# A change to a kernel

A Trainium2 kernel in raw Bass. Each change is traced through the code before it is run; then its result is given, and at the end why.

## The inputs

The reference program's inputs, by name, type and shape:

~~~text
x: float32 [128, 128, 128]
adj: float32 [128, 128, 128]
nodemask: float32 [128, 128]
L0_gnn_W1: float32 [5, 128, 256]
L0_gnn_b1: float32 [5, 256]
L0_gnn_W2: float32 [5, 256, 128]
L0_gnn_b2: float32 [5, 128]
L0_gnn_fusion_w: float32 [5]
L0_ffn_Wg: float32 [8, 128]
L0_ffn_bg: float32 [8]
L0_ffn_W1: float32 [8, 512, 128]
L0_ffn_b1: float32 [8, 512]
L0_ffn_W2: float32 [8, 128, 512]
L0_ffn_b2: float32 [8, 128]
L1_gnn_W: float32 [128, 128]
L1_gnn_b: float32 [128]
L1_ffn_sW1: float32 [128, 128]
L1_ffn_sb1: float32 [128]
L1_ffn_sW2: float32 [128, 128]
L1_ffn_sb2: float32 [128]
L1_ffn_sW3: float32 [128, 128]
L1_ffn_sb3: float32 [128]
L1_ffn_eW1: float32 [4, 128, 128]
L1_ffn_eb1: float32 [4, 128]
L1_ffn_eW2: float32 [4, 128, 64]
L1_ffn_eb2: float32 [4, 64]
L1_ffn_eW3: float32 [4, 64, 128]
L1_ffn_eb3: float32 [4, 128]
L1_ffn_gW: float32 [128, 4]
L1_ffn_gb: float32 [4]
~~~

## The kernel

This version passes the check below. Parts that the changes do not touch are left out, as marked.

~~~python
import numpy as np
import concourse.bass as bass
from concourse import mybir
from contextlib import ExitStack
F32 = mybir.dt.float32
F16 = mybir.dt.float16
F32R = mybir.dt.float32r
I32 = mybir.dt.int32
U16 = mybir.dt.uint16
ALU = mybir.AluOpType
ACT = mybir.ActivationFunctionType
AX = mybir.AxisListType
P = 128
B = 128
N = P
D = P
R = 4
# ... lines 18 to 28 left out
E0 = 8
# ... lines 30 to 32 left out
NT = (2 * B * N + E0 * (TILE - 1)) // TILE
NTP = NT
TB = 8
MB = B // TB
# ... lines 37 to 46 left out
def consts():
    i = np.arange(P)
    ident = np.eye(P, dtype=np.float32)
# ... lines 50 to 54 left out
    before = (i[:, None] < i[None, :]).astype(np.float32)
    b8 = (np.arange(E0)[None, :] < np.arange(E0)[:, None]).astype(np.float32)
    cf = np.concatenate([
# ... lines 58 to 60 left out
        np.broadcast_to(np.arange(P, dtype=np.float32), (P, P)),
        i[:, None].astype(np.float32),
        np.broadcast_to(np.arange(NTP, dtype=np.float32), (P, NTP)),
# ... lines 64 to 67 left out
    ], axis=1)
    ch = np.concatenate([
        before, np.ones((P, P), np.float32),
        np.broadcast_to(np.arange(P, dtype=np.float32), (P, P)),
        np.broadcast_to(np.arange(NCOL, dtype=np.float32), (P, NCOL)),
    ], axis=1).astype(np.float16)
# ... lines 74 to 79 left out
CF_C = CF_J + NTP
CF_Q = CF_C + B
CF_W = CF_Q + E0 + 2
CH_U, CH_1, CH_I, CH_H = 0, P, 2 * P, 3 * P
CH_W = 3 * P + NCOL
def build(nc, x_tok, x_grp, a_grp, w_grp, fus, wg, bg, w_exp, a_t, w_gcn, b_gcn, mask_t,
# ... lines 86 to 90 left out
    top = ExitStack()
    with top:
        def alloc(ctx, name, shape, dt=F32):
            return ctx.enter_context(nc.sbuf_tensor(name, shape, dt))
        def bank(ctx, name, shape, dt=F32):
            return ctx.enter_context(nc.psum_tensor(name, shape, dt))
        def sem(name):
            return top.enter_context(nc.semaphore(name))
# ... lines 99 to 123 left out
        xtok = alloc(top, "xtok", [P, B, D])
        cf = alloc(top, "cf", [P, CF_W])
        ch = alloc(top, "ch", [P, CH_W], F16)
        mhalf = alloc(top, "mhalf", [P, 2 * R])
        ident = cf[:, CF_ID:CF_ID + P]
        pos_i = alloc(top, "pos_i", [P, 2, B], I32)
        prob = alloc(top, "prob", [P, 2, B])
# ... lines 131 to 136 stand in the diff
        wall = alloc(top, "wall", [P, E0, EW])
        wgcn = alloc(top, "wgcn", [P, D])
        bgcn = alloc(top, "bgcn", [P, D])
        maskt = alloc(top, "maskt", [P, B])
        ws = alloc(top, "ws", [P, 3 * P])
        bs = alloc(top, "bs", [P, 2])
        w1 = alloc(top, "w1", [P, E1, P])
        w2 = alloc(top, "w2", [P, E1, P // 2])
        w3 = alloc(top, "w3", [P, 2, D])
        be = alloc(top, "be", [P, E1 + 2])
        vraw = alloc(top, "vraw", [KV, R, D])
        gws = alloc(top, "gws", [P, E1])
        gbs = alloc(top, "gbs", [P, E1])
        selraw = alloc(top, "selraw", [2 * R * E1, R, 2, P])
        lc_loaded = sem("l_consts_loaded")
        NC = 13
# ... lines 153 to 159 stand in the diff
        sel = alloc(early, "sel", [2 * GR, 2 * 32])
        wgt = alloc(early, "wgt", [P, E0])
        bgs = alloc(early, "bgs", [P, E0])
        an = [alloc(early, f"an{p}", [P, 2 * R, N]) for p in range(2)]
# ... lines 164 to 166 left out
        with ExitStack() as ctx:
            RG = 2 * R
            NB = B // RG
# ... lines 170 to 172 left out
            need = [max(min(t for t, (g, b) in enumerate(order)
                            if g == h and (b + 1) * R * GPT[g] >= min(B, RG * (i + 1)))
                        for h in range(len(GROUPS))) for i in range(NB)]
# ... lines 176 to 224 left out
            set_ = sem("g_set")
# ... lines 226 to 273 left out
            with nc.Block() as block:
                @block.sync
                def _(sp):
# ... lines 277 to 305 left out
                    sp.dma_start(cf[:, CF_ID:CF_ID + P], cf_d[:, CF_ID:CF_ID + P]).then_inc(id_loaded, 16)
                    sp.dma_start(fw[:, :], fus).then_inc(c_loaded, 16)
                    load(1)
                    sp.dma_start(cf[:, CF_ID + P:CF_W], cf_d[:, CF_ID + P:CF_W]).then_inc(rest_loaded, 16)
# ... lines 310 to 338 left out
                    for p in range(2):
                        sp.wait_ge(xln_stored[p], 8 * NB + 1)
# ... lines 341 to 343 left out
                def _(pool):
# ... lines 345 to 349 left out
                    def add(j):
# ... lines 351 to 384 left out
                    for k, m in ((1, 4), (2, 2)):
                        pool.wait_ge(deg_ready, NB + k)
                        nc.gpsimd.tensor_tensor(dsum[:, 0:m, :], dsum[:, 0:m, :], dsum[:, m:2 * m, :], ALU.add)\
                          .then_inc(deg_ready, 1)
                    pool.wait_ge(deg_ready, NB + 3)
                    nc.gpsimd.tensor_tensor(deg[:, :], dsum[:, 0, :], dsum[:, 1, :], ALU.add).then_inc(deg_ready, 1)
                    pool.wait_ge(deg_ready, NB + 4)
                @block.scalar
                def _(act):
                    for p in range(2):
                        act.sem_inc(rows_stored[p], 1)
                        act.sem_inc(xln_stored[p], 1)
# ... lines 397 to 440 left out
                def _(pe):
# ... lines 442 to 448 left out
                    pe.wait_ge(set_, 1)
# ... lines 450 to 522 left out
                def _(dve):
                    nc.vector.memset(ones[:, :], 1.0).then_inc(set_, 1)
                    dve.sem_inc(os_ready, 1)
                    def fusion():
# ... lines 527 to 529 left out
                        nc.vector.tensor_scalar(fe[:, :], fw[:, :], fm[:, 0:1], None, ALU.subtract).then_inc(fus_s, 1)
# ... lines 531 to 533 left out
                        nc.vector.reciprocal(fm[:, 2:3], fm[:, 1:2]).then_inc(fus_s, 1)
                        dve.wait_ge(fus_s, 4)
                        nc.vector.tensor_scalar(fw[:, :], fe[:, :], fm[:, 2:3], None, ALU.mult).then_inc(fus_s, 1)
# ... lines 537 to 542 left out
                    dve.sem_inc(lg_ready, 1)
# ... lines 544 to 549 left out
                    for t in TURNS:
# ... lines 551 to 559 left out
                        def step(ins):
                            ins.then_inc(tk, 1)
# ... lines 562 to 565 left out
                        if second:
                            if b % (NB // 2) == 0:
                                dve.wait_ge(x_loaded[b // (NB // 2)], 64)
# ... lines 569 to 591 left out
                        if middle:
                            dve.wait_ge(y_done, t)
                            nc.vector.tensor_tensor(ys[:, :, :], p_y[:, :, :],
                                                    dinv[(t - 1) % GA][:, :].unsqueeze(2).to_broadcast([P, R, D]),
                                                    ALU.mult).then_inc(ys_ready, 1)
# ... lines 597 to 614 left out
                        if middle:
# ... lines 616 to 620 left out
                            nc.vector.tensor_scalar(b2w[q][:, :], wj[q][:, GWID - D:GWID], wb[:, jw:jw + 1],
                                                    None, ALU.mult).then_inc(b2_s, 1)
                        if first:
# ... lines 624 to 631 left out
                            nc.vector.scalar_tensor_tensor(xsb[p][:, :], st[p][:, :, 1], -1.0, dsc[p][:, :],
                                                           ALU.mult, ALU.mult).then_inc(xsb_ready, 1)
                            dve.sem_inc(dinv_s, 1)
                        if back:
                            dve.wait_ge(z_done, t - 1)
                            nc.vector.tensor_tensor(zs[:, :, :], p_z[:, :, :],
                                                    dinv[(t - 2) % GA][:, :].unsqueeze(2).to_broadcast([P, R, D]),
                                                    ALU.mult).then_inc(zs_ready, 1)
# ... lines 640 to 658 left out
                        if back:
                            dve.wait_ge(o_done, t - 1)
                            dve.wait_ge(b2_s, t - 1)
                            for k in range(R):
                                last = nc.vector.scalar_tensor_tensor(os_[p][:, k, :], p_z[:, k, :],
                                                                      wdi[p][:, k:k + 1], b2w[p][:, :],
                                                                      ALU.mult, ALU.add)
                            last.then_inc(os_ready, 1)
                        if search:
                            after(8)
                            step(nc.vector.tensor_tensor(wd[:, :, :], wd[:, :, :], pri, ALU.mult))
                            nc.vector.tensor_tensor(dif[:, RG * c:RG * c + RG], tv[1][:, :], tv[0][:, :],
                                                    ALU.subtract)
                            after(9)
                            step(largest(tv[2], wd))
                        if logits:
                            dve.wait_ge(lg_done, c + 2)
                            dve.wait_ge(tk, TK * c + 8) if search else None
                            nc.vector.tensor_tensor(lt[:, :, :], p_lg.rearrange("p (b e) -> p b e", e=E0),
                                                    bgs[:, :].unsqueeze(1).to_broadcast([P, RG, E0]), ALU.add)\
                              .then_inc(lg_ready, 1)
                        if search:
                            after(10)
                            step(same(m1, wd, tv[2]))
                        if second:
                            dve.wait_ge(groot_done, b + 1)
                            nc.vector.scalar_tensor_tensor(gnb[u][:, :], gst[u][:, :, 1], -1.0, groot[u][:, :],
                                                           ALU.mult, ALU.mult).then_inc(gnb_ready, 1)
                        if search:
                            after(11)
                            step(nc.vector.tensor_tensor(mb[:, RG * c:RG * c + RG, :], m0, m1, ALU.add))
        early.close()
# ... lines 691 to 697 stand in the diff
            b8 = alloc(ctx, "b8", [P, E0, E0])
            base = alloc(ctx, "base", [P, E0])
            base4 = alloc(ctx, "base4", [P, E0], F16)
            end = alloc(ctx, "end", [P, E0])
            totx = alloc(ctx, "totx", [P, 2, 4 * E0], F16)
            bsel = alloc(ctx, "bsel", [P, E0])
            bq = alloc(ctx, "bq", [P, 1])
            win_i = alloc(ctx, "win_i", [P, MB], I32)
            neg_win = alloc(ctx, "neg_win", [P, MB])
            pos_f = alloc(ctx, "pos_f", [P, 2, B])
# ... lines 708 to 723 stand in the diff
            p_rows = [bank(ctx, f"p_rows{p}", [P, 512]) for p in range(2)]
            p_id = bank(ctx, "p_id", [P, 512])
            p_dis = bank(ctx, "p_dis", [P, 512])
            p_win = p_dis[:, 2 * P:2 * P + MB]
            s = sem("s_steps")
            exp_done = sem("s_exp_done")
            tot_done = sem("s_tot_done")
# ... lines 731 to 744 left out
            dis_turned = sem("s_dis_turned")
            deg_safe = sem("s_deg_safe")
            dis_done = sem("s_dis_done")
            with nc.Block() as block:
                @block.gpsimd
                def _(pool):
                    pool.wait_ge(deg_safe, 1)
                    nc.gpsimd.tensor_tensor(dis_g[:, :], deg[:, :], mhalf[:, 0:1].to_broadcast([P, N]), ALU.pow)\
                      .then_inc(dis_done, 1)
                    pool.wait_ge(dis_done, 1)
# ... lines 755 to 765 left out
                def _(act):
                    nc.scalar.activation(dif[:, :], dif[:, :], ACT.Exp).then_inc(exp_done, 1)
# ... lines 768 to 774 stand in the diff
                        nc.scalar.activation(gap[m % 2][:, :], ch[:, CH_H:CH_H + NCOL], ACT.Abs,
                                             bias=neg_win[:, m:m + 1]).then_inc(gap_ready, 1)
                    def hot(m):
                        act.wait_ge(gap_ready, m + 1)
                        last = nc.scalar.activation(oh[:, m, :], gap[m % 2][:, :], ACT.Relu, scale=-1.0, bias=1.0)
                        if m + 2 < MB:
# ... lines 781 to 788 left out
                    for m in range(MB):
# ... lines 790 to 794 left out
                        if m + AHEAD < MB:
                            hot(m + AHEAD)
                @block.tensor
                def _(pe):
# ... lines 799 to 803 left out
                    nc.tensor.matmul(p_cnt[:, 0:E0], ones16, totx[:, 0, 0:E0], start=True, stop=True)\
                      .then_inc(cnt_done, 1)
                    earlier = ch[:, CH_U:CH_U + P].rearrange("p (m t) -> p t m", t=TB)
                    for j in range(4):
                        for h in range(2):
                            last = nc.tensor.matmul(p_win[32 * j:32 * j + 32, :], totx[:, h, :], earlier[:, 2 * j + h, :],
                                                    start=(h == 0), stop=(h == 1))
                    last.then_inc(win_done, 1)
                    half = [slice(h * B // 2, (h + 1) * B // 2) for h in range(2)]
# ... lines 813 to 819 left out
                    for h in range(2):
                        nc.tensor.matmul(p_rank[h][:, :, :], ones16,
                                         base4[:, :].unsqueeze(1).to_broadcast([P, B // 2, E0]),
                                         start=False, stop=True).then_inc(rank_done, 1)
                    def place(m):
                        pe.wait_ge(rows_ready, m + 1)
                        nc.tensor.matmul(p_id[:, 0:NCOL], rows_[m % 2][:, :], oh[:, m, :],
# ... lines 827 to 846 stand in the diff
                    def step(ins):
# ... lines 848 to 857 stand in the diff
                            totx[:, h, 2 * E0 * h:2 * E0 * h + 2 * E0].rearrange("p (w e) -> p w e", e=E0),
                            p_tot[:, 0:E0].unsqueeze(1).to_broadcast([P, 2, E0]))
                    last.then_inc(tot_ready, 1)
                    nc.vector.tensor_tensor(tu[:, :, :], p_tot[:, 0:E0].unsqueeze(1).to_broadcast([P, B, E0]),
                                            ch[:, CH_U:CH_U + P].unsqueeze(2).to_broadcast([P, B, E0]), ALU.mult)\
                      .then_inc(tu_ready, 1)
                    dve.wait_ge(cnt_done, 1)
                    step(nc.vector.tensor_scalar(cnt_i[:, :], p_cnt[:, 0:E0], float(TILE - 1), None, ALU.add))
                    step(nc.vector.tensor_single_scalar(cnt_i[:, :], cnt_i[:, :], TILE.bit_length() - 1,
                                                        ALU.logical_shift_right))
                    step(nc.vector.tensor_copy(ntl[:, :], cnt_i[:, :]))
                    step(nc.vector.tensor_tensor(b8[:, :, :], ntl[:, :].unsqueeze(1).to_broadcast([P, E0, E0]),
                                                 cf[:, CF_B8:CF_B8 + E0 * E0].rearrange("p (a b) -> p a b", b=E0),
                                                 ALU.mult))
                    step(nc.vector.tensor_reduce(base[:, :], b8[:, :, :], AX.X, ALU.add))
                    nc.vector.tensor_scalar(base4[:, :], base[:, :], float(TILE // P), None, ALU.mult)\
                      .then_inc(base_ready, 1)
                    step(nc.vector.tensor_tensor(bsel[:, :], base[:, :], cf[:, CF_Q:CF_Q + E0], ALU.mult))
                    nc.vector.tensor_tensor(end[:, :], base[:, :], ntl[:, :], ALU.add)
                    step(nc.vector.tensor_reduce(bq[:, :], bsel[:, :], AX.X, ALU.add))
                    dve.wait_ge(win_done, 1)
                    step(nc.vector.tensor_scalar(win_i[:, :], p_win, bq[:, 0:1], cf[:, CF_Q + E0:CF_Q + E0 + 1],
                                                 ALU.add, ALU.add))
                    step(nc.vector.tensor_single_scalar(win_i[:, :], win_i[:, :], P.bit_length(),
# ... lines 882 to 888 stand in the diff
                            if k == 0:
                                dve.wait_ge(rank_done, h + 1)
                            last = nc.vector.tensor_tensor(wide[:, b, :], mask[k][:, b, :], p_rank[h][:, :, :], ALU.mult)
                        step(last)
                        step(nc.vector.tensor_reduce(pos_f[:, k, :], wide[:, :, :], AX.X, ALU.add))
                    step(nc.vector.tensor_copy(pos_i[:, :, :], pos_f[:, :, :]))
                    nc.vector.tensor_single_scalar(lo_i[:, :, :], pos_i[:, :, :], P - 1, ALU.bitwise_and)
                    step(nc.vector.tensor_scalar(par_i[:, :, :], pos_i[:, :, :], P.bit_length() - 1, 1,
                                                 ALU.logical_shift_right, ALU.bitwise_and))
# ... lines 898 to 924 stand in the diff
                            last = nc.vector.tensor_tensor(
                                lc[m % 2][:, k, :, :].rearrange("p t (a d) -> p t a d", d=2),
                                iota.unsqueeze(1).to_broadcast([P, TB, P // 2, 2]),
# ... lines 928 to 944 stand in the diff
                                                 ALU.add, ALU.max))
        lgp.close()
        with ExitStack() as ctx:
# ... lines 948 to 953 left out
            hr = [alloc(ctx, f"ehr{k}", [P, W]) for k in range(2)]
            hh = alloc(ctx, "ehh", [P, HC, W], F32R)
# ... lines 956 to 962 stand in the diff
            p_yo = bank(ctx, "p_eyo", [P, R, D])
            cols1 = lambda c: slice(c * P, (c + 1) * P)
            cols2 = lambda c: slice(H0 + c * D, H0 + (c + 1) * D)
# ... lines 966 to 972 stand in the diff
            h_done = sem("e_h_done")
            hr_ready = sem("e_hr_ready")
# ... lines 975 to 977 left out
            y_done = sem("e_y_done")
            yt_ready = sem("e_yt_ready")
# ... lines 980 to 985 stand in the diff
                    dst = y_d.rearrange("(t p) d -> p t d", p=P)
                    for j in range(NTP):
# ... lines 988 to 990 left out
                    for p in range(2):
                        sp.wait_ge(stored[p], 16 * ((NTP + 1 - p) // 2) + 1)
# ... lines 993 to 1005 stand in the diff
                    for j in range(2, NTP):
                        pool.wait_ge(x_done, j - 1)
# ... lines 1008 to 1098 left out
                def _(dve):
                    dve.sem_inc(stored[0], 1)
                    dve.sem_inc(stored[1], 1)
                    dve.sem_inc(hl_ready, 2)
                    def take(j, p, w, half, ready):
# ... lines 1104 to 1106 left out
                        nc.vector.tensor_tensor(wl[p][:, cols], w[:, cols], wh[p][:, cols].bitcast(F32),
                                                ALU.subtract).then_inc(ready, 1)
                    def of_tile(j):
                        e = dve.value_load(texp[0:1, bass.ds(j, 1)], min_val=0, max_val=E0 - 1)
                        return wall[:, bass.ds(e, 1), :].rearrange("p a w -> p (a w)")
# ... lines 1112 to 1114 left out
                    def x_lo(j, p):
                        dve.wait_ge(xh_ready, j + 1)
                        nc.vector.tensor_tensor(xl[p][:, :], p_x[:, :, :].rearrange("p r d -> p (r d)"),
                                                xh[p][:, :].bitcast(F32), ALU.subtract).then_inc(xl_ready, 1)
                    def h_lo(j, c):
                        dve.wait_ge(hh_ready, HC * j + c + 1)
                        nc.vector.tensor_tensor(hl[:, c, :], hr[c % 2][:, :], hh[:, c, :].bitcast(F32), ALU.subtract)\
                          .then_inc(hl_ready, 1)
                    def rows(j, p):
                        dve.wait_ge(y_done, j + 1)
                        nc.vector.tensor_scalar(yt[p][:, :], p_y[p][:, :], bc[p][:, HC:HC + 1], None,
                                                ALU.add).then_inc(yt_ready, 1)
                    def turn(i, p, after, before):
# ... lines 1128 to 1139 left out
                            x_lo(j + 1, q)
                        h_lo(j, 2)
# ... lines 1142 to 1151 stand in the diff
                    rows(NTP - 1, (NTP - 1) % 2)
        with ExitStack() as ctx:
            NB = B // R
# ... lines 1155 to 1157 left out
            cwd = alloc(ctx, "cwd", [2 * R * E1, R, P], F32R)
            wg1 = alloc(ctx, "wg1", [P, D])
# ... lines 1160 to 1166 stand in the diff
            rd = alloc(ctx, "rd", [P, R])
            nbm = alloc(ctx, "nbm", [P, R])
# ... lines 1169 to 1194 left out
            set_ = sem("l_set")
            v_s = sem("l_v_s")
            sum_done = sem("l_sum_done")
# ... lines 1198 to 1204 stand in the diff
            root_done = [sem(f"l_root_done{k}") for k in range(2)]
            nb_ready = [sem(f"l_nb_ready{k}") for k in range(2)]
# ... lines 1207 to 1223 left out
            exp_done = sem("l_exp_done")
# ... lines 1225 to 1236 left out
            with nc.Block() as block:
                @block.sync
                def _(sp):
                    def load(j, p):
                        sp.dma_start(at[p][:, :, :], a_t[:, bass.ds(R * j, R), :]).then_inc(a_loaded[p], 16)
                    def body(i, p, complete, norm, aggregate, hidden, finish):
# ... lines 1243 to 1247 left out
                        if finish:
                            sp.wait_ge(out_ready, j - 2)
                            sp.dma_start(out.rearrange("b n d -> n b d")[:, bass.ds(R * (j - 4), R), :],
                                         outx[p][:, :, :]).then_inc(stored[p], 16)
                    turns5(sp, NB, body)
                    for p in range(2):
                        sp.wait_ge(stored[p], 8 * NB + 1)
                @block.gpsimd
                def _(pool):
                    def rows(j, p, c, ks):
# ... lines 1258 to 1264 stand in the diff
                        nc.gpsimd.tensor_tensor(root[k][:, :], pre[k][:, :], mhalf[:, 0:R], ALU.pow)\
                          .then_inc(root_done[k], 1)
                    def body(i, p, complete, norm, aggregate, hidden, finish):
                        j = i + p
# ... lines 1269 to 1275 stand in the diff
                            rows(j + 1, q, 0, range(R))
                        if complete:
                            roots(j + 1, 0)
                        early = R // 2 if isinstance(j, int) and j <= 2 else R
                        if more:
                            rows(j + 1, q, 1, range(early))
                        if norm:
# ... lines 1283 to 1289 stand in the diff
                @block.scalar
                def _(act):
                    act.sem_inc(stored[0], 1)
                    act.sem_inc(stored[1], 1)
                    act.wait_ge(set_, 2)
# ... lines 1295 to 1297 left out
                    def normalise(b, k, scale):
                        act.wait_ge(nb_ready[k], b + 1)
                        act.sem_inc(passed, 1)
                        for r in range(R):
                            last = nc.scalar.activation(
                                xn[k][:, r, :], xtok[:, bass.ds(R * b + r, 1), :].rearrange("p a d -> p (a d)"),
                                ACT.Identity, scale=scale[:, r:r + 1], bias=nb[k][:, r:r + 1])
                        last.then_inc(xn_ready[k], 1)
                    def body(i, p, complete, norm, aggregate, hidden, finish):
# ... lines 1307 to 1322 left out
                        if aggregate:
                            act.wait_ge(hl_done, j - 1)
                            act.sem_inc(passed, 1)
# ... lines 1326 to 1335 left out
                        if hidden:
                            relu(c, 1, he[1][:, :], be[:, 1:2])
                            act.wait_ge(d_ready, 2 * j - 5)
                            nc.scalar.activation(sm[1][:, :, :], sm[1][:, :, :], ACT.Exp).then_inc(exp_done, 1)
                        if norm:
                            normalise(j - 1, 0, rd)
                        if hidden:
# ... lines 1343 to 1345 left out
                            nc.scalar.activation(sv[4][:, :], sv[4][:, :], ACT.Exp).then_inc(exp_done, 1)
# ... lines 1347 to 1352 left out
                def _(pe):
# ... lines 1354 to 1375 left out
                    def body(i, p, complete, norm, aggregate, hidden, finish):
# ... lines 1377 to 1410 left out
                        if finish:
                            pe.wait_ge(cw_ready, j - 3)
                            nc.tensor.transpose(p_ta[:, 0, :],
                                                cws[:, :, :, :].rearrange("p c r e -> p (c r e)").bitcast(F32),
                                                ident).then_inc(ct_done, 1)
# ... lines 1416 to 1445 left out
                    pe.wait_ge(set_, 5)
                    turns5(pe, NB, body)
                @block.vector
                def _(dve):
# ... lines 1450 to 1458 stand in the diff
                    nc.vector.tensor_copy(cwt[:, :], outx[1][0:KV, 0, :])
                    nc.vector.tensor_copy(cws[:, :, :, :].rearrange("p c r e -> p (c r e)"), outx[0][:, 0, :])\
                      .then_inc(set_, 1)
# ... lines 1462 to 1465 left out
                    nc.vector.tensor_tensor(dm[:, :], dis[:, :], maskt[:, :], ALU.mult)
                    nc.vector.tensor_copy(vout[:, :, :], vraw[:, :, :]).then_inc(v_s, 1)
                    dve.wait_ge(v_s, 2)
                    for a, b in ((32, 64), (96, 97)):
                        hi = vout[a:b, :, :].bitcast(F32)
                        nc.vector.tensor_tensor(vout[a:b, :, :], vraw[a:b, :, :], hi, ALU.subtract)\
                          .then_inc(set_, 1)
                    dve.wait_ge(sum_done, 1)
                    nc.vector.tensor_tensor(wg1[:, :], bgcn[:, :], p_out[:, 0, :], ALU.subtract).then_inc(v_s, 1)
                    dve.wait_ge(v_s, 3)
                    nc.vector.scalar_tensor_tensor(wg1[:, :], wg1[:, :], 1.0 / D, wgcn[:, :], ALU.mult, ALU.add)\
                      .then_inc(set_, 1)
# ... lines 1478 to 1480 left out
                    nc.vector.tensor_tensor(w1l[:, 0:E1, :], w1[:, :, :], w1h[:, 0:E1, :].bitcast(F32), ALU.subtract)
                    nc.vector.tensor_tensor(w1l[:, E1, :], ws[:, 0:P], w1h[:, E1, :].bitcast(F32), ALU.subtract)\
                      .then_inc(set_, 1)
                    pri = cf[:, CF_PRI + E0 - E1:CF_PRI + E0].unsqueeze(1).to_broadcast([P, R, E1])
                    over = lambda v: v[:, :].unsqueeze(2).to_broadcast([P, R, E1])
                    row = lambda b, r: xtok[:, bass.ds(R * b + r, 1), :].rearrange("p a d -> p (a d)")
# ... lines 1487 to 1492 left out
                    def body(i, p, complete, norm, aggregate, hidden, finish):
# ... lines 1494 to 1501 left out
                        def choice(k, r):
                            ins = nc.vector.scalar_tensor_tensor(row(j, r), yg[p][:, k, r, :],
# ... lines 1504 to 1515 left out
                        if norm:
# ... lines 1517 to 1521 left out
                            dve.sem_inc(passed, 1)
# ... lines 1523 to 1540 left out
                        if finish:
                            dve.wait_ge(ct_done, j - 3)
                            nc.vector.tensor_tensor(cwd[:, :, :],
# ... lines 1544 to 1546 left out
                                                    ALU.mult).then_inc(cwd_ready, 1)
                        if norm:
# ... lines 1549 to 1553 left out
                            nc.vector.scalar_tensor_tensor(nbm[:, :], st[0][:, :, 1], -1.0, rd[:, :],
                                                           ALU.mult, ALU.mult).then_inc(rd_s, 1)
                        if aggregate:
                            dve.wait_ge(gr_ready, j - 1)
                            dve.sem_inc(passed, 1)
                            batch = xtok[:, bass.ds(R * b, R), :]
                            nc.vector.tensor_tensor(batch, batch, gr[:, :, :], ALU.add).then_inc(x3_ready, 1)
# ... lines 1561 to 1564 left out
                        if aggregate:
                            dve.wait_ge(x3_ready, j - 1)
                            dve.sem_inc(passed, 1)
                            stats(b, 1)
                        if hidden:
                            dve.wait_ge(exp_done, 2 * j - 5)
# ... lines 1571 to 1610 left out
                        if aggregate:
                            dve.wait_ge(root_done[1], j - 1)
                            nc.vector.scalar_tensor_tensor(nb[1][:, :], st[1][:, :, 1], -1.0, root[1][:, :],
                                                           ALU.mult, ALU.mult).then_inc(nb_ready[1], 1)
                        if hidden:
# ... lines 1616 to 1619 left out
                            dve.wait_ge(exp_done, 2 * j - 4)
                            router(nc.vector.tensor_scalar(sv[5][:, :], sv[4][:, :], 1.0, None, ALU.add))
                            after(16)
                            nc.vector.reciprocal(sv[5][:, :], sv[5][:, :])
# ... lines 1624 to 1626 left out
                            nc.vector.tensor_tensor(sv[6][:, :], sv[4][:, :], sv[5][:, :], ALU.mult)\
# ... lines 1628 to 1631 left out
                            nc.vector.tensor_tensor(cw[:, :, :], sm[3][:, :, :], sm[5][:, :, :], ALU.add)\
                              .then_inc(cw_s, 1)
                        if finish:
                            dve.wait_ge(out_done, j - 3)
                            dve.wait_ge(stored[p], 8 * i - 31)
                            dve.sem_inc(passed, 1)
                            nc.vector.tensor_tensor(outx[p][:, :, :], xtok[:, bass.ds(R * (j - 4), R), :],
                                                    p_out[:, :, :], ALU.add).then_inc(out_ready, 1)
                        if hidden:
# ... lines 1641 to 1646 left out
                            nc.vector.tensor_tensor(cws[:, 1, :, :], cw[:, :, :], cws[:, 0, :, :].bitcast(F32),
                                                    ALU.subtract).then_inc(cw_ready, 1)
                        if complete:
                            dve.wait_ge(gathered[p], 64 * i + 128)
# ... lines 1651 to 1659 stand in the diff
                                choice(1, r)
                    turns5(dve, NB, body)
def layout(x, adj, nodemask, L0_gnn_W1, L0_gnn_b1, L0_gnn_W2, L0_gnn_b2, L0_gnn_fusion_w, L0_ffn_Wg, L0_ffn_bg,
# ... lines 1663 to 1671 left out
    for g, nodes in enumerate(GROUPS):
        n, per = GN[g], GPT[g]
        for b in range(GB[g]):
            for k in range(R):
                first = (b * R + k) * per
                for s, graph in enumerate(range(first, min(first + per, B))):
                    r = slice(s * n, (s + 1) * n)
                    x_grp[j, r, k, :] = x[graph][nodes]
                    a_grp[j, r, k, r] = adj[graph][np.ix_(nodes, nodes)].T
            w_grp[j] = np.concatenate([
                L0_gnn_W1[g], L0_gnn_W2[g].reshape(2, P, D).transpose(1, 0, 2).reshape(P, 2 * D),
                L0_gnn_b1[g].reshape(2, P).T, every(L0_gnn_b2[g])], axis=1)
# ... lines 1684 to 1689 left out
        np.zeros((P, E0, 1), f)], axis=2)
# ... lines 1691 to 1695 left out
    cf, ch, sel, selp = consts()
# ... lines 1697 to 1720 left out
~~~

## The check

Each version is built for the chip and then run in the instruction-level simulator with its race detector on. The run must end, and the outputs must be finite and agree with the reference within bounds. A version can fail by a data race, a semaphore race, a deadlock, NaN or inf, wrong values, a read of memory that it has not written, or a refusal by the build. The simulator fills memory that was never written with NaN and refuses most reads of bytes that still belong to an earlier tile.

## Change 1, to the kernel above

~~~diff
--- before.py
+++ after.py
@@ -131,6 +131,8 @@
         dis = alloc(top, "dis", [P, B])
         ids = alloc(top, "ids", [P, NCOL], I32)
         texp = alloc(top, "texp", [P, NTP], I32)
+        tex = alloc(top, "tex", [P, NTP])
+        dif = alloc(top, "dif", [P, B])
         x_loaded = [sem("x_loaded_first"), sem("x_loaded_second")]
         half_set = sem("half_set")
         passed = sem("passed")
@@ -153,7 +155,6 @@
         lgp = top.enter_context(ExitStack())
         mask = [alloc(lgp, f"mask{k}", [P, B, E0]) for k in range(2)]
         mb = alloc(lgp, "mb", [P, B, E0], F16)
-        dif = alloc(lgp, "dif", [P, B])
         dsum = alloc(lgp, "deg_sums", [P, 2 * R, N])
         deg = alloc(lgp, "deg", [P, N])
         early = top.enter_context(ExitStack())
@@ -691,7 +692,6 @@
         with ExitStack() as ctx:
             wide = alloc(ctx, "wide", [P, B, E0])
             dis_g = alloc(ctx, "dis_g", [P, N])
-            pm = alloc(ctx, "pm", [P, B])
             tu = alloc(ctx, "tu", [P, B, E0], F16)
             cnt_i = alloc(ctx, "cnt_i", [P, E0], I32)
             ntl = alloc(ctx, "ntl", [P, E0])
@@ -708,16 +708,14 @@
             lo_i = alloc(ctx, "lo_i", [P, 2, B], I32)
             par_i = alloc(ctx, "par_i", [P, 2, B], I32)
             lo2 = alloc(ctx, "lo2", [P, 2, B, 2], F16)
-            par = alloc(ctx, "par", [P, 2, B], F16)
-            val = alloc(ctx, "val", [P, 2, B, E0], F16)
-            mt = alloc(ctx, "mt", [P, 2, B // 2, 2, 4 * E0], F16)
+            part = [alloc(ctx, f"part{w}", [P, 2, B]) for w in range(2)]
+            mt = alloc(ctx, "mt", [P, 2, B // 2, 8 * E0], F16)
             lc = [alloc(ctx, f"lc{p}", [P, 2, TB, P], F16) for p in range(2)]
             rows_ = [alloc(ctx, f"window_rows{p}", [P, P], F16) for p in range(2)]
             gap = [alloc(ctx, f"gap{p}", [P, NCOL], F16) for p in range(2)]
             oh = alloc(ctx, "oh", [P, MB, NCOL], F16)
             idh = alloc(ctx, "idh", [P, NCOL], F16)
             tge = alloc(ctx, "tge", [P, NTP, E0])
-            tex = alloc(ctx, "tex", [P, NTP])
             p_rank = [bank(ctx, f"p_rank{h}", [P, B // 2, E0]) for h in range(2)]
             p_tot = bank(ctx, "p_tot", [P, 512])
             p_cnt = bank(ctx, "p_cnt", [P, 512])
@@ -768,7 +766,7 @@
                     zero = ch[:, CH_I:CH_I + 2 * E0].unsqueeze(1).to_broadcast([P, B // 2, 2 * E0])
                     for k in range(2):
                         for h in range(2):
-                            last = nc.scalar.activation(mt[:, k, :, h, 2 * E0 * (1 - h):2 * E0 * (1 - h) + 2 * E0],
+                            last = nc.scalar.activation(mt[:, k, :, 2 * E0 * (1 + h):2 * E0 * (1 + h) + 2 * E0],
                                                         zero, ACT.Copy, scale=0.0)
                     last.then_inc(pad_ready, 1)
                     def distance(m):
@@ -827,20 +825,21 @@
                                          start=(m == 0), stop=(m == MB - 1)).then_inc(id_done, 1)
                     pe.wait_ge(pad_ready, 1)
                     for m in range(MB):
+                        if m == MB - 1:
+                            pe.wait_ge(dis_done, 1)
+                            nc.tensor.transpose(p_dis[:, 0:N], dis_g[:, :], ident).then_inc(dis_turned, 1)
                         pe.wait_ge(hot_ready, m + 1)
                         for j in range(4):
                             for h in range(2):
                                 for k in range(2):
                                     last = nc.tensor.matmul(p_rows[m % 2][32 * j:32 * j + 32, 0:P],
-                                                            mt[:, k, m * TB // 2 + j, h, :],
+                                                            mt[:, k, m * TB // 2 + j, 4 * E0 * h:4 * E0 * h + 4 * E0],
                                                             lc[m % 2][:, k, 2 * j + h, :],
                                                             start=(h == 0 and k == 0), stop=(h == 1 and k == 1))
                         last.then_inc(rows_done, 1)
                         if m >= 1:
                             place(m - 1)
                     place(MB - 1)
-                    pe.wait_ge(dis_done, 1)
-                    nc.tensor.transpose(p_dis[:, 0:N], dis_g[:, :], ident).then_inc(dis_turned, 1)
                 @block.vector
                 def _(dve):
                     count = [0]
@@ -848,10 +847,8 @@
                         count[0] += 1
                         ins.then_inc(s, 1)
                         dve.wait_ge(s, count[0])
-                    nc.vector.memset(totx[:, :, :], 0.0)
                     nc.vector.tensor_scalar(deg[:, :], deg[:, :], 1.0, 1e-8, ALU.add, ALU.add).then_inc(deg_safe, 1)
-                    code = cf[:, CF_C:CF_C + B].unsqueeze(2).to_broadcast([P, B, E0])
-                    step(nc.vector.tensor_tensor(val[:, 0, :, :], mask[0][:, :, :], code, ALU.mult))
+                    step(nc.vector.memset(totx[:, :, :], 0.0))
                     dve.wait_ge(tot_done, 1)
                     for h in range(2):
                         last = nc.vector.tensor_copy(
@@ -882,7 +879,6 @@
                                                         ALU.logical_shift_right))
                     nc.vector.tensor_scalar(neg_win[:, :], win_i[:, :], -2.0, cf[:, CF_Q + E0 + 1:CF_Q + E0 + 2],
                                             ALU.mult, ALU.add).then_inc(win_ready, 1)
-                    nc.vector.tensor_tensor(val[:, 1, :, :], mask[1][:, :, :], code, ALU.mult)
                     for k in range(2):
                         for h in range(2):
                             b = slice(h * B // 2, (h + 1) * B // 2)
@@ -898,27 +894,19 @@
                     nc.vector.tensor_copy(lo2[:, :, :, :].rearrange("p k b d -> p (k b) d"),
                                           lo_i[:, :, :].rearrange("p k b -> p (k b)").unsqueeze(2)
                                           .to_broadcast([P, 2 * B, 2]))
-                    step(nc.vector.tensor_copy(par[:, :, :], par_i[:, :, :]))
-                    def part(k, c, w):
-                        a = slice(c * B // 4, (c + 1) * B // 4)
-                        return [mt[:, k, a, h, 2 * E0 * h + E0 * w:2 * E0 * h + E0 * w + E0] for h in range(2)]
-                    def half_(x, k, c, h):
-                        return x[:, k, c * B // 2:(c + 1) * B // 2].rearrange("p (i h) -> p h i", h=2)[:, h, :]
+                    code = cf[:, CF_C:CF_C + B].unsqueeze(1).to_broadcast([P, 2, B])
+                    step(nc.vector.tensor_tensor(part[1][:, :, :], par_i[:, :, :], code, ALU.mult))
+                    step(nc.vector.tensor_tensor(part[0][:, :, :], code, part[1][:, :, :], ALU.subtract))
+                    used = mt[:, :, :, :].rearrange("p k i (q c) -> p k i q c", c=2 * E0)
+                    for w in range(2):
+                        for k in range(2):
+                            nc.vector.tensor_tensor(
+                                used[:, k, :, 0:4:3, E0 * w:E0 * w + E0],
+                                mask[k][:, :, :].rearrange("p (i h) e -> p i h e", h=2),
+                                part[w][:, k, :].rearrange("p (i h) -> p i h", h=2).unsqueeze(3)
+                                .to_broadcast([P, B // 2, 2, E0]), ALU.mult)
                     iota = ch[:, CH_I:CH_I + P].rearrange("p (a d) -> p a d", d=2)
                     for m in range(MB):
-                        if m % (MB // 2) == 0:
-                            c = m // (MB // 2)
-                            v = val[:, :, c * B // 2:(c + 1) * B // 2, :].rearrange("p k (i h) e -> p k h i e", h=2)
-                            for k in range(2):
-                                for h in range(2):
-                                    last = nc.vector.tensor_tensor(
-                                        part(k, c, 1)[h], v[:, k, h, :, :],
-                                        half_(par, k, c, h).unsqueeze(2).to_broadcast([P, B // 4, E0]), ALU.mult)
-                            step(last)
-                            for k in range(2):
-                                for h in range(2):
-                                    nc.vector.tensor_tensor(part(k, c, 0)[h], v[:, k, h, :, :], part(k, c, 1)[h],
-                                                            ALU.subtract)
                         if m >= 2:
                             dve.wait_ge(rows_done, m - 1)
                         for k in range(2):
@@ -928,17 +916,12 @@
                                 lo2[:, k, TB * m:TB * m + TB, :].unsqueeze(2).to_broadcast([P, TB, P // 2, 2]),
                                 ALU.is_equal)
                         last.then_inc(hot_ready, 1)
+                    dve.wait_ge(dis_turned, 1)
+                    nc.vector.tensor_copy(dis[:, :], p_dis[:, 0:N])
                     step(nc.vector.tensor_tensor(tge[:, :, :],
                                                  cf[:, CF_J:CF_J + NTP].unsqueeze(2).to_broadcast([P, NTP, E0]),
                                                  end[:, :].unsqueeze(1).to_broadcast([P, NTP, E0]), ALU.is_ge))
                     step(nc.vector.tensor_reduce(tex[:, :], tge[:, :, :], AX.X, ALU.add))
-                    step(nc.vector.tensor_scalar(texp[:, :], tex[:, :], float(E0 - 1), None, ALU.min))
-                    dve.wait_ge(exp_done, 1)
-                    step(nc.vector.tensor_scalar(pm[:, :], dif[:, :], 1.0, None, ALU.add))
-                    step(nc.vector.reciprocal(prob[:, 0, :], pm[:, :]))
-                    step(nc.vector.tensor_tensor(prob[:, 1, :], dif[:, :], prob[:, 0, :], ALU.mult))
-                    dve.wait_ge(dis_turned, 1)
-                    nc.vector.tensor_copy(dis[:, :], p_dis[:, 0:N])
                     dve.wait_ge(id_done, MB)
                     step(nc.vector.tensor_copy(idh[:, :], p_id[:, 0:NCOL]))
                     step(nc.vector.tensor_scalar(ids[:, :], idh[:, :].bitcast(U16), float(-CODE), 0.0,
@@ -956,7 +939,6 @@
             hl = alloc(ctx, "ehl", [P, HC, W], F32R)
             yt = [alloc(ctx, f"eyt{p}", [P, W]) for p in range(2)]
             yo = [alloc(ctx, f"eyo{p}", [P, R, D]) for p in range(2)]
-            idx = [alloc(ctx, f"eidx{p}", [P, R], I32) for p in range(2)]
             p_x = bank(ctx, "p_ex", [P, R, D])
             p_h = [bank(ctx, f"p_eh{c}", [P, W]) for c in range(HC)]
             p_y = [bank(ctx, f"p_ey{p}", [P, W]) for p in range(2)]
@@ -966,7 +948,6 @@
             w1_ready = sem("e_w1_ready")
             w2_ready = sem("e_w2_ready")
             gathered = pair("e_gathered")
-            idx_ready = sem("e_idx_ready")
             x_done = sem("e_x_done")
             xh_ready = sem("e_xh_ready")
             xl_ready = sem("e_xl_ready")
@@ -980,6 +961,7 @@
             yo_done = sem("e_yo_done")
             yo_ready = sem("e_yo_ready")
             stored = pair("e_stored")
+            set_ = sem("e_set")
             with nc.Block() as block:
                 @block.sync
                 def _(sp):
@@ -993,13 +975,10 @@
                 @block.gpsimd
                 def _(pool):
                     def gather(j, p):
-                        nc.gpsimd.tensor_copy(idx[p][:, :], ids[:, bass.ds(j * R, R)]).then_inc(idx_ready, 1)
-                        pool.wait_ge(idx_ready, j + 1)
-                        pool.sem_inc(passed, 1)
                         for k in range(R):
                             pool.indirect_dma_start(
                                 out=xg[p][:, k, :], out_offset=None, in_=xln_d,
-                                in_offset=bass.IndirectOffsetOnAxis(ap=idx[p][:, k:k + 1], axis=0))\
+                                in_offset=bass.IndirectOffsetOnAxis(ap=ids[:, R * j + k:R * j + k + 1], axis=0))\
                                 .then_inc(gathered[p], 16)
                     gather(0, 0)
                     gather(1, 1)
@@ -1142,10 +1121,17 @@
                         if after and before:
                             take(j + 1, q, w, 1, w2_ready)
                         h_lo(j, 3)
+                    nc.vector.tensor_scalar(texp[:, :], tex[:, :], float(E0 - 1), None, ALU.min).then_inc(set_, 1)
+                    dve.wait_ge(set_, 1)
                     for t in range(2):
                         w = of_tile(t)
                         take_1(t, t, w)
                         take(t, t, w, 1, w2_ready)
+                    nc.vector.tensor_scalar(prob[:, 1, :], dif[:, :], 1.0, None, ALU.add).then_inc(set_, 1)
+                    dve.wait_ge(set_, 2)
+                    nc.vector.reciprocal(prob[:, 0, :], prob[:, 1, :]).then_inc(set_, 1)
+                    dve.wait_ge(set_, 3)
+                    nc.vector.tensor_tensor(prob[:, 1, :], dif[:, :], prob[:, 0, :], ALU.mult)
                     x_lo(0, 0)
                     for j in range(NTP):
                         turn(j - j % 2, j % 2, j < NTP - 1, j >= 1)
@@ -1160,7 +1146,6 @@
             dm = alloc(ctx, "dm", [P, B])
             at = [alloc(ctx, f"at{p}", [P, R, P]) for p in range(2)]
             yg = [alloc(ctx, f"yg{p}", [P, 2, R, D]) for p in range(2)]
-            idx = [alloc(ctx, f"idx{p}", [P, 2, R], I32) for p in range(2)]
             st = [alloc(ctx, f"st_l{k}", [P, R, 3]) for k in range(2)]
             pre = [alloc(ctx, f"pre_l{k}", [P, R]) for k in range(2)]
             root = [alloc(ctx, f"root_l{k}", [P, R]) for k in range(2)]
@@ -1198,7 +1183,6 @@
             cw_s = sem("l_cw_s")
             a_loaded = pair("l_a_loaded")
             gathered = pair("l_gathered")
-            idx_ready = sem("l_idx_ready")
             a_ready = sem("l_a_ready")
             x2_ready = sem("l_x2_ready")
             pre_ready = [sem(f"l_pre_ready{k}") for k in range(2)]
@@ -1258,7 +1242,7 @@
                         for k in ks:
                             pool.indirect_dma_start(
                                 out=yg[p][:, c, k, :], out_offset=None, in_=y_d,
-                                in_offset=bass.IndirectOffsetOnAxis(ap=idx[p][:, c, k:k + 1], axis=0))\
+                                in_offset=bass.IndirectOffsetOnAxis(ap=pos_i[:, c, R * j + k:R * j + k + 1], axis=0))\
                                 .then_inc(gathered[p], 16)
                     def roots(n, k):
                         pool.wait_ge(pre_ready[k], n)
@@ -1269,7 +1253,6 @@
                         q = 1 - p
                         more = complete and not (isinstance(j, int) and j == NB - 1)
                         if more:
-                            pool.wait_ge(idx_ready, j + 2)
                             if norm:
                                 pool.wait_ge(x2_ready, 2 * j)
                             pool.sem_inc(passed, 1)
@@ -1283,7 +1266,6 @@
                             roots(j, 1)
                         if more:
                             rows(j + 1, q, 1, range(early, R))
-                    pool.wait_ge(idx_ready, 1)
                     rows(0, 0, 0, range(R))
                     rows(0, 0, 1, range(R))
                     turns5(pool, NB, body)
@@ -1450,9 +1432,6 @@
                     dve.sem_inc(h_ready, 2)
                     dve.sem_inc(out_ready, 1)
                     dve.sem_inc(rc_ready, 1)
-                    for p in range(2):
-                        last = nc.vector.tensor_copy(idx[p][:, :, :], pos_i[:, :, R * p:R * p + R])
-                        last.then_inc(idx_ready, 1)
                     nc.vector.memset(outx[1][:, 0, :], 1.0)
                     nc.vector.memset(outx[0][:, 0, :], 0.0).then_inc(v_s, 1)
                     dve.wait_ge(v_s, 1)
@@ -1651,9 +1630,6 @@
                             dve.sem_inc(passed, 1)
                             for r in range(R):
                                 choice(0, r)
-                            if not (isinstance(j, int) and j >= NB - 2):
-                                nc.vector.tensor_copy(idx[p][:, :, :], pos_i[:, :, bass.ds(R * (j + 2), R)])\
-                                  .then_inc(idx_ready, 1)
                             dve.wait_ge(x2_ready, 2 * j + 1)
                             dve.sem_inc(passed, 1)
                             for r in range(R):
~~~

### Trace

1. The hunks, in order.
 - `tex` and `dif` move to the `top` stack.
 - `pm`, `par` and `val` go. `part[0..1]` [P,2,B] F32 is new. `mt` becomes [P,2,B//2,8*E0].
 - ACT zero padding of `mt` is re-indexed.
 - PE: the `p_dis` transpose moves ahead of the row matmuls of m = MB-1, and the `mt` slice is re-indexed.
 - DVE: the `totx` memset becomes a step and `val[0]`/`val[1]` are dropped. The `mt` fill becomes four multiplies before the m loop, and the `dis` copy moves up. `texp` and `prob` leave the block, and with them the `exp_done` wait.
 - Expert block: `idx` and `idx_ready` are dropped, `set_` ("e_set") is added, gathers index `ids` directly, and `texp` and `prob` are computed here.
 - Last block: `idx`, `idx_ready`, its waits and its copies are dropped; gathers index `pos_i`.

2. Space. TILE = R*P = 512 would make NTP 71, so `tex` costs 284 bytes. `dif` costs 512 in the later phases only. The middle phase loses 512 + 512 + 4096 and gains 2048. Growth is small and the full total cannot be formed, because allocations are left out.

3. Layout of `mt`. The old pair (h, 2*E0*(1-h)) is flat 32h + 16 - 16h = 16 + 16h with E0 = 8. The new offset 2*E0*(1+h) is the same. The old data offset for w is 32h + 16h + 8w: 0 + 8w for h = 0 and 48 + 8w for h = 1. The view `(q c)` with c = 16 and `0:4:3` picks q = 0 and 3, that is 0 and 48. The matmul slice `4*E0*h` reads 0:32 and 32:64. Padding covers 16:32 and 32:48, so every byte is written and nothing overlaps.

4. Shapes and values. Out is [128, 64, 2, 8]; the mask view and the broadcast `part` view match, three free dims each. Old: part 1 was mask*code*par and part 0 the difference. New: `part[1] = par_i*code`, `part[0] = code - part[1]`, then times the mask, which is algebraically the same. `par_i` is int32 beside an fp32 operand; the Trainium skill says VectorE converts integer operands, exact below 2^24, and this one is 0 or 1. All operands are SBUF tensors on VectorE.

5. Are the `mt` writes visible to PE? The multiplies have no increment, but the later `last.then_inc(hot_ready, 1)` sits behind them in the VectorE queue, which the skill's PSUM page calls strict FIFO. PE waits `hot_ready, m + 1` before reading. `part` and `par_i` are behind steps with waits. Padding is behind `pad_ready`. Closed.

6. The `totx` memset is now stepped before the copies overwrite parts of it. `tu` needs nothing removed. `deg_safe` is incremented earlier than or as before.

7. Can the moved transpose cycle or collide? PE at m = MB-1 waits `dis_done, 1`. Pool needs only `deg_safe`, which DVE gives first. DVE's loop at m = MB-1 waits `rows_done, MB-2`, given by PE at m = MB-3, then raises `hot_ready` to MB and only then waits `dis_turned`. PE's transpose precedes its wait for MB, so there is no cycle. `p_win` shares the `p_dis` bank; its reader `win_i` is a completed step before the first `hot_ready`, so the transpose does not overlap it. DVE's read of `p_dis` waits for `dis_turned`, and PE then writes only `p_rows` and `p_id`, other banks.

8. `dif` without `exp_done`. ACT's Exp runs first on its queue. `hot(m)` waits `gap_ready`, raised by later ACT work, so Exp has finished by ACT's own later waits. The DVE read is in the next Block. Moving `dif` to `top` keeps it from the reuse of `lgp` space. Closed.

9. `prob`: `dif+1` into slot 1, wait 2; reciprocal into slot 0, wait 3; product into slot 1. `set_` counts 1 (`texp`), 2, 3. The product has no increment, but later DVE increments such as `xl_ready` follow it and its use is expected in the last block's choices. `tex` was finished by a step. `texp` is waited on before `of_tile(0)`.

10. Does another engine read `texp` early in the expert block? `of_tile` is defined inside the DVE function and its visible use is there. The ACT and PE bodies, lines 1008 to 1098, are left out. No printed line shows another reader.

11. Expert gathers: `for j in range(2, NTP)` is Python, so `R*j + k` is a number; the last is 4*70+3 = 283, within the range the old `bass.ds(j * R, R)` reached. `ids` is not rewritten, and the `x_done` wait that guards `xg` stays. Only the guard of `idx` itself disappears with `idx`.

12. Last block: did `pool.wait_ge(idx_ready, j + 2)` also guard `yg`? At turn j, `rows(j+1, q, 0, ...)` overwrites `yg[q]`, last read in turn j-1. The remaining wait is `x2_ready, 2*j` under `norm`. DVE waits `x2_ready, 2*j + 1` between `choice(0, r)` and `choice(1, r)`, so turn j-1 ends at 2j and the wait covers both choices. At j = 0, `yg[1]` has no earlier reader; norm works on j-1, so it holds from j = 1. The count `gathered[p] >= 64*i + 128` is 128 for i = 0 and 256 for i = 2: eight DMAs of 16 per tile, unchanged. The next increments on that semaphore come only after the DVE wait has passed.

13. Are `pos_i` bytes stable? They are written by a step in the middle block; afterwards only read. For c = 0 or 1 and tile j, the old copy took `pos_i[:, :, R*j : R*j+R]`; the new column R*j + k is the same entry.

14. Is j a number here? `isinstance(j, int)` and `bass.ds(R * j, R)` suggest `turns5` may run a register loop; its body is left out. If so, the plain slice `R * j + k:R * j + k + 1` and an offset operand at a register address must be accepted by the builder, where the old `idx[p]` had a fixed address. If `turns5` unrolls, the slice is a plain one. The expert loop also kept `bass.ds` with a Python j, so that idiom is no proof. This stays open as a risk of refusal, not a shown fault.

15. Weighing. Values, ordering and bank use close. The riskiest new access is the direct gather over `yg` without `idx_ready`, closed by `pool.wait_ge(x2_ready, 2 * j)`. The residual risk is a build refusal from step 14, then a hidden reader of `texp`. The forecast is a pass.

Verdict before the run: it passes the check (chance of passing: 72 in 100).

### Result

The version passed the check. It also gave the right result on a Trainium2 chip.

## Why change 1 passed

A near version failed with a data race:

~~~text
RaceCondition: Single-core race (core 0)
WRITE(totx) without proper synchronization with prior op WRITE(totx) which is DVE instruction #636, but this WRITE is only synchronized with DVE instructions through #635.
Prior Instruction I-3718 : DVE Memset out=[dt.uint32@totx_set:[[32, 128], [1, 32]]] mode=Const constant=0 
Current Instruction I-3721 : DVE TensorCopy wait:S[s_tot_done]>=1 out=[dt.float16@totx_set:[[64, 128], [1, 16]]] in=[dt.float32@p_tot_set:[[512, 128], [0, 2], [1, 8]]] 
~~~

From that version to this one:

~~~diff
--- before.py
+++ after.py
@@ -848,6 +848,6 @@
                         ins.then_inc(s, 1)
                         dve.wait_ge(s, count[0])
-                    nc.vector.memset(totx[:, :, :], 0.0)
                     nc.vector.tensor_scalar(deg[:, :], deg[:, :], 1.0, 1e-8, ALU.add, ALU.add).then_inc(deg_safe, 1)
+                    step(nc.vector.memset(totx[:, :, :], 0.0))
                     dve.wait_ge(tot_done, 1)
                     for h in range(2):
~~~

The easiest place to break was the start of the VectorE stream. `totx` is zeroed, then `nc.vector.tensor_copy` overwrites 16 fp16 columns of it for each `h`. The rule, shown by the message, is that two VectorE writes of the same bytes need a wait or an explicit drain that covers the first; queue order alone does not satisfy the detector. The version that passes has `step(nc.vector.memset(totx[:, :, :], 0.0))`, and `step` increments `s` and waits for the count.

The kernel before the change had a bare memset too. There the next `step`, on the `val[:, 0, :, :]` multiply, waited for a later VectorE instruction and so covered the memset. Change 1 removes that multiply. The near version kept the bare memset. Its `deg` instruction increments `deg_safe`, on which VectorE does not wait, and `dve.wait_ge(tot_done, 1)` gives no cover: the message has I-3721 with that wait, still synchronized only through #635, while the memset, I-3718, is #636.

The Trainium skill says the VectorE DRAIN does not make a same-engine read-after-write safe; it does not measure this write-after-write. The near version's behaviour on a chip is not run. The version with the step passed the simulator and gave the right result on a chip.

The trace in hindsight. Step 6 holds the deciding fact: the memset "is now stepped before the copies overwrite parts of it". It does not say that the removed `val[0]` step had covered the bare memset, and step 15 names the `yg` gathers as the riskiest access instead. The recounts hold: 5120 bytes lost against 2048 gained, pads at 16 and 32, `x2_ready` at 2j after turn j-1, `gathered` at 128 and 256. Step 2's 71 tiles and step 11's index 283 rest on TILE = 512, which is not printed. Step 9's use of `prob`, step 10 and step 14 rest on left-out lines. The build and run settle step 14's doubt about a refusal, and no race from a hidden early reader of `texp` was reported.

To carry over. When a change deletes an instruction that carried an increment and a same-engine wait, list the earlier instructions without one that this wait covered. Check that each of them whose bytes are read or written again still has a wait or an explicit drain that covers it.
